# Widening the matmul-picked share of the edge gathers (conv1 and rational layers) and rescheduling its steps across the tensor, scalar and vector engines

A Trainium2 kernel in raw Bass, reviewed for correctness before it was run.

## The reference

~~~python
import numpy as np
import jax
import jax.numpy as jnp
def _softmax(x, axis=-1):
    return jax.nn.softmax(x, axis=axis)
def _gelu(x):
    return jax.nn.gelu(x, approximate=True)
def _silu(x):
    return jax.nn.silu(x)
def _sigmoid(x):
    return jax.nn.sigmoid(x)
def _layernorm(x, axis=-1, eps=1e-05):
    m = jnp.mean(x, axis=axis, keepdims=True)
    v = jnp.var(x, axis=axis, keepdims=True)
    return (x - m) / jnp.sqrt(v + eps)
def _scatter_add(tgt, idx, src, axis=0):
    return tgt.at[idx].add(src)
def _segment_sum(src, seg, n):
    return jax.ops.segment_sum(src, seg, n)
kernel_name = 'mk_gnn_preln_d4_gnn_r8_5d4e81'
def setup_inputs(seed: int=0):
    np.random.seed(seed)
    _w = jnp.asarray
    def _rec_inputs():
        import jax
        import jax.numpy as jnp
        _gk = jax.random.key(seed)
        x = -0.0009044 + 1 * jax.random.normal(jax.random.fold_in(_gk, 1), (12500, 16), jnp.float32)
        src = jax.random.randint(jax.random.fold_in(_gk, 2), (400000,), 0, 12500, jnp.int32)
        dst = jnp.minimum((12500 * jax.random.uniform(jax.random.fold_in(_gk, 3), (400000,)) ** 2.0).astype(jnp.int32), 99999)
        _o = jnp.argsort(dst, stable=True)
        src = src[_o]
        dst = dst[_o]
        edge_attr_16 = -0.00010739 + 0.99994 * jax.random.normal(jax.random.fold_in(_gk, 12), (400000, 16), jnp.float32)
        edge_attr_4 = -0.000192005 + 0.999979 * jax.random.normal(jax.random.fold_in(_gk, 13), (400000, 4), jnp.float32)
        edge_type_90 = jax.random.randint(jax.random.fold_in(_gk, 15), (400000,), 0, 90, jnp.int32)
        edge_weight = jax.random.uniform(jax.random.fold_in(_gk, 16), (400000,), jnp.float32, 0.0, 1)
        return (x, src, dst, edge_attr_16, edge_attr_4, edge_type_90, edge_weight)
    x, src, dst, edge_attr_16, edge_attr_4, edge_type_90, edge_weight = _rec_inputs()
    def _L0_gnn_setup():
        import jax, jax.numpy as jnp
        import numpy as np
        N_NODES = 12500
        N_EDGES = 400000
        F_IN, HID, F_OUT = (16, 64, 16)
        def gcn_conv(x, W, b, src, dst, n):
            x = x @ W
            loops = jnp.arange(n, dtype=src.dtype)
            s = jnp.concatenate([src, loops])
            d = jnp.concatenate([dst, loops])
            deg = jax.ops.segment_sum(jnp.ones_like(d, dtype=x.dtype), d, num_segments=n)
            dinv = jnp.where(deg > 0, jax.lax.rsqrt(deg), 0.0)
            norm = dinv[s] * dinv[d]
            out = jax.ops.segment_sum(x[s] * norm[:, None], d, num_segments=n)
            return out + b
        key = jax.random.key(seed)
        ks = jax.random.split(key, 6)
        x = jax.random.normal(ks[0], (N_NODES, F_IN), jnp.float32)
        edge_index = jax.random.randint(ks[1], (2, N_EDGES), 0, N_NODES, dtype=jnp.int32)
        W1 = jax.random.normal(ks[2], (F_IN, HID), jnp.float32) / np.sqrt(F_IN)
        b1 = jnp.zeros((HID,), jnp.float32)
        W2 = jax.random.normal(ks[3], (HID, F_OUT), jnp.float32) / np.sqrt(HID)
        b2 = jnp.zeros((F_OUT,), jnp.float32)
        return {'x': x, 'edge_index': edge_index, 'W1': W1, 'b1': b1, 'W2': W2, 'b2': b2}
    _L0_gnn_all = _L0_gnn_setup()
    _L0_gnn_in = {k: v for k, v in _L0_gnn_all.items() if k in ('W1', 'b1', 'W2', 'b2')}
    del _L0_gnn_all
    def _L1_gnn_setup():
        import jax, jax.numpy as jnp
        import numpy as np
        N, E, IN, OUT, R, B = (6250, 100000, 16, 16, 90, 30)
        key = jax.random.key(seed)
        ks = jax.random.split(key, 9)
        h = jax.random.normal(ks[0], (N, IN), dtype=jnp.float32)
        he = jax.random.normal(ks[1], (E, IN), dtype=jnp.float32)
        Ws = jax.random.normal(ks[2], (OUT, IN), dtype=jnp.float32) * 0.1
        Wa = jax.random.normal(ks[3], (1, 3 * OUT), dtype=jnp.float32) * 0.1
        weight = jax.random.normal(ks[4], (B, IN, OUT), dtype=jnp.float32) * 0.1
        w_comp = jax.random.normal(ks[5], (R, B), dtype=jnp.float32) * 0.1
        src = jax.random.randint(ks[6], (E,), 0, N)
        dst = jax.random.randint(ks[7], (E,), 0, N)
        rel_type = jax.random.randint(ks[8], (E,), 0, R)
        return {'h': h, 'he': he, 'Ws': Ws, 'Wa': Wa, 'weight': weight, 'w_comp': w_comp, 'src': src, 'dst': dst, 'rel_type': rel_type}
    _L1_gnn_all = _L1_gnn_setup()
    _L1_gnn_in = {k: v for k, v in _L1_gnn_all.items() if k in ('Ws', 'Wa', 'weight', 'w_comp')}
    del _L1_gnn_all
    def _L2_gnn_setup():
        import jax, jax.numpy as jnp
        import numpy as np
        N = 12500
        E = 125000
        IN_V = 16
        OUT_V = 16
        IN_E = 4
        EPS = 1e-05
        SLOPE = 0.01
        key = jax.random.key(seed)
        ks = jax.random.split(key, 9)
        v = jax.random.normal(ks[0], (N, IN_V), jnp.float32)
        e = jax.random.normal(ks[1], (E, IN_E), jnp.float32)
        edge_index = jax.random.randint(ks[2], (2, E), 0, N, jnp.int32)
        enet_w = jax.random.normal(ks[3], (IN_V * OUT_V, IN_E), jnp.float32) / np.sqrt(IN_E)
        enet_b = jax.random.normal(ks[4], (IN_V * OUT_V,), jnp.float32) * 0.01
        root = jax.random.normal(ks[5], (IN_V, OUT_V), jnp.float32) / np.sqrt(IN_V)
        bias = jax.random.normal(ks[6], (OUT_V,), jnp.float32) * 0.01
        gamma = jnp.ones((OUT_V,), jnp.float32) + 0.1 * jax.random.normal(ks[7], (OUT_V,), jnp.float32)
        beta = 0.1 * jax.random.normal(ks[8], (OUT_V,), jnp.float32)
        return {'v': v, 'e': e, 'edge_index': edge_index, 'enet_w': enet_w, 'enet_b': enet_b, 'root': root, 'bias': bias, 'gamma': gamma, 'beta': beta}
    _L2_gnn_all = _L2_gnn_setup()
    _L2_gnn_in = {k: v for k, v in _L2_gnn_all.items() if k in ('enet_w', 'enet_b', 'root', 'bias', 'gamma', 'beta')}
    del _L2_gnn_all
    def _L3_gnn_setup():
        import jax, jax.numpy as jnp
        import numpy as np
        N_NODES = 12500
        N_EDGES = 400000
        DIM = 16
        B, K, C, D, E, H = (0.1, 5.0, 1.0, 5.0, 0.9, 0.1)
        E_ = E
        key = jax.random.key(seed)
        k1, k2, k3, k4 = jax.random.split(key, 4)
        x = jax.random.uniform(k1, (N_NODES, DIM), dtype=jnp.float32)
        edge_src = jax.random.randint(k2, (N_EDGES,), 0, N_NODES, dtype=jnp.int32)
        edge_dst = jax.random.randint(k3, (N_EDGES,), 0, N_NODES, dtype=jnp.int32)
        edge_vals = jax.random.uniform(k4, (N_EDGES,), dtype=jnp.float32)
        return {'x': x, 'edge_src': edge_src, 'edge_dst': edge_dst, 'edge_vals': edge_vals}
    _L3_gnn_all = _L3_gnn_setup()
    _L3_gnn_in = {k: v for k, v in _L3_gnn_all.items() if k in ()}
    del _L3_gnn_all
    return {'x': x, 'src': src, 'dst': dst, 'edge_attr_16': edge_attr_16, 'edge_attr_4': edge_attr_4, 'edge_type_90': edge_type_90, 'edge_weight': edge_weight, 'L0_gnn_W1': _L0_gnn_in['W1'], 'L0_gnn_b1': _L0_gnn_in['b1'], 'L0_gnn_W2': _L0_gnn_in['W2'], 'L0_gnn_b2': _L0_gnn_in['b2'], 'L1_gnn_Ws': _L1_gnn_in['Ws'], 'L1_gnn_Wa': _L1_gnn_in['Wa'], 'L1_gnn_weight': _L1_gnn_in['weight'], 'L1_gnn_w_comp': _L1_gnn_in['w_comp'], 'L2_gnn_enet_w': _L2_gnn_in['enet_w'], 'L2_gnn_enet_b': _L2_gnn_in['enet_b'], 'L2_gnn_root': _L2_gnn_in['root'], 'L2_gnn_bias': _L2_gnn_in['bias'], 'L2_gnn_gamma': _L2_gnn_in['gamma'], 'L2_gnn_beta': _L2_gnn_in['beta']}
def reference(x, src, dst, edge_attr_16, edge_attr_4, edge_type_90, edge_weight, L0_gnn_W1, L0_gnn_b1, L0_gnn_W2, L0_gnn_b2, L1_gnn_Ws, L1_gnn_Wa, L1_gnn_weight, L1_gnn_w_comp, L2_gnn_enet_w, L2_gnn_enet_b, L2_gnn_root, L2_gnn_bias, L2_gnn_gamma, L2_gnn_beta):
    import jax
    import jax.numpy as jnp
    def _L0_gnn_ref(x, edge_index, W1, b1, W2, b2):
        import jax, jax.numpy as jnp
        import numpy as np
        N_NODES = 12500
        N_EDGES = 400000
        F_IN, HID, F_OUT = (16, 64, 16)
        def gcn_conv(x, W, b, src, dst, n):
            x = x @ W
            loops = jnp.arange(n, dtype=src.dtype)
            s = jnp.concatenate([src, loops])
            d = jnp.concatenate([dst, loops])
            deg = jax.ops.segment_sum(jnp.ones_like(d, dtype=x.dtype), d, num_segments=n)
            dinv = jnp.where(deg > 0, jax.lax.rsqrt(deg), 0.0)
            norm = dinv[s] * dinv[d]
            out = jax.ops.segment_sum(x[s] * norm[:, None], d, num_segments=n)
            return out + b
        n = x.shape[0]
        src, dst = (edge_index[0], edge_index[1])
        h = jax.nn.relu(gcn_conv(x, W1, b1, src, dst, n))
        return gcn_conv(h, W2, b2, src, dst, n)
    def _L1_gnn_ref(h, he, Ws, Wa, weight, w_comp, src, dst, rel_type):
        import jax, jax.numpy as jnp
        import numpy as np
        N, E, IN, OUT, R, B = (6250, 100000, 16, 16, 90, 30)
        n_nodes, in_dim = h.shape
        num_bases, _, out_dim = weight.shape
        num_rels = w_comp.shape[0]
        V = weight.reshape(in_dim, num_bases, out_dim)
        W_rel = jnp.matmul(w_comp, V).reshape(num_rels, in_dim, out_dim)
        h_src = h[src]
        z_src = h_src @ Ws.T
        z_dst = h[dst] @ Ws.T
        z_e = he @ Ws.T
        e = jnp.concatenate([z_src, z_e, z_dst], axis=1) @ Wa.T
        msg = jnp.einsum('ei,eio->eo', h_src, W_rel[rel_type]) * e
        h_out = jax.ops.segment_sum(msg, dst, num_segments=n_nodes)
        return h_out
    def _L2_gnn_ref(v, e, edge_index, enet_w, enet_b, root, bias, gamma, beta):
        import jax, jax.numpy as jnp
        import numpy as np
        N = 12500
        E = 125000
        IN_V = 16
        OUT_V = 16
        IN_E = 4
        EPS = 1e-05
        SLOPE = 0.01
        n = v.shape[0]
        src, dst = (edge_index[0], edge_index[1])
        w = (e @ enet_w.T + enet_b).reshape(-1, IN_V, OUT_V)
        msg = jnp.einsum('ei,eio->eo', v[src], w)
        summed = jax.ops.segment_sum(msg, dst, num_segments=n)
        cnt = jax.ops.segment_sum(jnp.ones((msg.shape[0],), v.dtype), dst, num_segments=n)
        out = summed / jnp.clip(cnt, 1.0)[:, None]
        out = out + v @ root + bias
        mu = out.mean(axis=0)
        var = out.var(axis=0)
        out = gamma * (out - mu) * jax.lax.rsqrt(var + EPS) + beta
        return jnp.where(out >= 0, out, SLOPE * out)
    def _L3_gnn_ref(x, edge_src, edge_dst, edge_vals):
        import jax, jax.numpy as jnp
        import numpy as np
        N_NODES = 12500
        N_EDGES = 400000
        DIM = 16
        B, K, C, D, E, H = (0.1, 5.0, 1.0, 5.0, 0.9, 0.1)
        E_ = E
        n = x.shape[0]
        f = B + x * (1.0 - x / K) * (x / C - 1.0)
        xi = x[edge_src]
        xj = x[edge_dst]
        msg = edge_vals[:, None] * xi * xj / (D + E_ * xi + H * xj)
        f = f + jax.ops.segment_sum(msg, edge_src, num_segments=n)
        return f
    edge_index = jnp.stack([src, dst])
    h = jnp.maximum(_layernorm(x, axis=-1), 0.0)
    x = x + _L0_gnn_ref(h, edge_index, L0_gnn_W1, L0_gnn_b1, L0_gnn_W2, L0_gnn_b2)
    h = jnp.maximum(_layernorm(x, axis=-1), 0.0)
    x = x + _L1_gnn_ref(h, edge_attr_16, L1_gnn_Ws, L1_gnn_Wa, L1_gnn_weight, L1_gnn_w_comp, src, dst, edge_type_90)
    h = jnp.maximum(_layernorm(x, axis=-1), 0.0)
    x = x + _L2_gnn_ref(h, edge_attr_4, edge_index, L2_gnn_enet_w, L2_gnn_enet_b, L2_gnn_root, L2_gnn_bias, L2_gnn_gamma, L2_gnn_beta)
    h = jnp.maximum(_layernorm(x, axis=-1), 0.0)
    x = x + _L3_gnn_ref(h, src, dst, edge_weight)
    return x
_drawn_inputs = setup_inputs
def setup_inputs(seed=0):
    import zlib
    import numpy as np
    out = dict(_drawn_inputs(seed))
    spreads = {'L0_gnn_b1': (0.0, 0.1), 'L0_gnn_b2': (0.0, 0.1)}
    factors = {'L2_gnn_enet_b': 8.0, 'L2_gnn_bias': 8.0}
    for name, (base, spread) in spreads.items():
        noise = np.random.default_rng([zlib.crc32(name.encode()), seed]).standard_normal(out[name].shape)
        drawn = base * np.exp(spread * noise) if base else spread * noise
        out[name] = jnp.asarray(drawn.astype(out[name].dtype))
    for name, factor in factors.items():
        out[name] = (out[name] * factor).astype(out[name].dtype)
    return out
~~~

## The kernel before

This version passed the check below.

Parts that the change does not touch are left out, as marked.

~~~python
from contextlib import ExitStack
import concourse.bass as bass
from concourse import mybir
ALU = mybir.AluOpType
ACT = mybir.ActivationFunctionType
AX = mybir.AxisListType
F32 = mybir.dt.float32
F16 = mybir.dt.float16
BF16 = mybir.dt.bfloat16
I32 = mybir.dt.int32
P = 128
F = 16
TILES = 25
WIN = 4
DENSE = {"conv1": 2, "rat": 2}
FPB = 4
FAR = 2.0 ** 100
PADDED = TILES + 1
NOWHERE = 200
PAIR_ORDER = (0, 0, 1, 0, 2, 1, 1, 2)
MATE_ORDER = (0, 1, 0, 2, 0, 1, 2, 1)
GROUP = 4
COPIES = 5
PARTS = 3
BANK = 512
EPS = 1e-5
SLOPE = 0.01
FB, FK, FC, FD, FE, FH = 0.1, 5.0, 1.0, 5.0, 0.9, 0.1
def build_program(nc, x, src, dst, edge_attr_16, edge_attr_4, edge_type_90, edge_weight, gcn_w1, gcn_b1, gcn_w2,
                  gcn_b2, rel_ws, rel_wa, rel_weight, rel_comp, net_w, net_b, net_root, net_bias, net_gamma,
                  net_beta, out):
    N = x.shape[0]
    E = src.shape[0]
    CE = P * TILES
    CHUNKS = E // CE
    NWIN = (N + P - 1) // P
    NGRP = (NWIN + GROUP - 1) // GROUP
    NW = NGRP * GROUP
    NROW = NW * P
    AW = NW + WIN
    LAST = N - (NWIN - 1) * P
    HID = gcn_w1.shape[1]
    BASES = rel_weight.shape[0]
    RELS = rel_comp.shape[0]
    KE = edge_attr_4.shape[1]
    RW = F + 1
    RPB = BANK // RW
    RBANKS = RELS // RPB
    NETW = (KE + 1) * F
    NODEW = NETW + F
    assert NW == 4 * TILES
    assert E == CE * CHUNKS and CHUNKS % 2 == 1 and RELS == RPB * RBANKS and TILES % COPIES == 0
    PAIRS = CHUNKS // 2
    SPAN = WIN * P
    def land(name):
        return 16 * (TILES - DENSE.get(name, 0))
    tab1 = nc.dram_tensor("tab1", [NROW, F], F32).ap()
    tab2 = nc.dram_tensor("tab2", [NROW, F], F32).ap()
    tab_rel = nc.dram_tensor("tab_rel", [NROW * RELS, RW], F32).ap()
    tab_net = nc.dram_tensor("tab_net", [NROW, NETW], F32).ap()
    tab3 = nc.dram_tensor("tab3", [NROW, F], F32).ap()
    rel_index = nc.dram_tensor("rel_index", [E], I32).ap()
    w_rel_flat = nc.dram_tensor("w_rel_flat", [RELS * F * F], F32).ap()
    meta_dram = nc.dram_tensor("meta_dram", [CHUNKS, 4], I32).ap()
    base_dram = nc.dram_tensor("base_dram", [CHUNKS], F32).ap()
    sums = [nc.dram_tensor(f"sums{k}", [N + P, F], F32).ap() for k in range(COPIES)]
# ... lines 67 to 73 left out
    with ctx:
        def sb(name, shape, dt=F32):
            return ctx.enter_context(nc.sbuf_tensor(name, shape, dt))
        def sem(name):
            return ctx.enter_context(nc.semaphore(name))
# ... lines 79 to 100 left out
        earlier = sb("earlier", [P, P], BF16)
        identity_b = sb("identity_b", [P, P], BF16)
        identity = sb("identity", [P, P])
        ones_f = sb("ones_f", [P, P])
# ... lines 105 to 124 left out
        h_stack = hot_flat.rearrange("p (w q f) -> p w q f", w=NW, q=P // F)
        near_hot = sb("near_hot", [P, max(DENSE.values()), 2, P], BF16)
        near_int = sb("near_int", [P, 2, max(DENSE.values())], I32)
        near_b = sb("near_b", [P, 2, max(DENSE.values())], BF16)
        near_mask = sb("near_mask", [P, FPB, NWIN], BF16)
        unused = sb("unused", [P, FPB, NWIN])
        hot_t = hot_flat.rearrange("p (w e) -> p w e", w=WIN)
        net_parts = dst_row[0:F, :].bitcast(BF16)[:, 0:PARTS * NODEW].rearrange("i (q n) -> i q n", q=PARTS)
        mat_parts = dst_row[0:F, :].bitcast(BF16)[:, 0:PARTS * RELS * RW].rearrange("i (q n) -> i q n", q=PARTS)
        LOW = PAIR_ORDER.index(2) * F
        equal = own[:, :, :].rearrange("p w f -> p (w f)").bitcast(BF16)[:, 0:CE].rearrange("p (j q) -> p j q", q=P)
        part_sum = sb("part_sum", [P, WIN, 2 * F])
        src_row = [sb(f"src_row{s}", [P, CE], I32) for s in range(2)]
        near_table = {"conv1": src_row[0][:, :].bitcast(BF16),
                      "rat": acc[:, :, :].rearrange("p w f -> p (w f)").bitcast(BF16)}
        near_table = {n: t[:, 0:PARTS * F * AW].rearrange("p (q w) -> p q w", w=AW) for n, t in near_table.items()}
        int_c = dst_row[:, 0:CHUNKS * TILES]
# ... lines 142 to 179 left out
        pass_ps = ctx.enter_context(nc.psum_tensor("pass_ps", [P, BANK], F32))
        turn_ps = ctx.enter_context(nc.psum_tensor("turn_ps", [P, BANK], F32))
        big_ps = [ctx.enter_context(nc.psum_tensor(f"big_ps{k}", [P, RBANKS, BANK], F32)) for k in range(2)]
        stack_ps = [t[:, 0:P // 2].bitcast(BF16) for t in (turn_ps, pass_ps)]
        near_banks = {"conv1": [big_ps[0][:, b, :] for b in range(3)] + [big_ps[1][:, 0, :]],
                      "rat": [big_ps[0][:, b, :] for b in range(3)] + [pass_ps[:, :]]}
        pool_turns = sem("pool_turns")
        near_table_ready = {n: sem(f"near_table_ready_{n}") for n in DENSE}
        consts = sem("consts")
        in_x = sem("in_x")
# ... lines 190 to 209 left out
        table_out = [sem(f"table_out{k}") for k in range(5)]
        hot_ready = {s: sem(f"hot_ready_{s}") for s in ("conv1", "conv2", "rel", "net", "rat")}
        pass_done = {s: sem(f"pass_done_{s}") for s in hot_ready}
        gathering = ("conv1", "conv2", "rel", "net", "rat")
        index_in = {s: [sem(f"index_in_{s}{k}") for k in range(2)] for s in gathering}
        gathered = {s: [sem(f"gathered_{s}{k}") for k in range(2)] for s in gathering}
        rows_free = {s: [sem(f"rows_free_{s}{k}") for k in range(2)] for s in gathering}
        attr_in = {s: [sem(f"attr_in_{s}{k}") for k in range(2)] for s in ("rel", "net")}
        near_split = {n: sem(f"near_split_{n}") for n in DENSE}
        near_rows_ps = {n: sem(f"near_rows_ps_{n}") for n in DENSE}
        near_hot_ready = {n: sem(f"near_hot_ready_{n}") for n in DENSE}
        near_ready = {n: [sem(f"near_ready_{n}{b}") for b in range(F // FPB)] for n in DENSE}
        near_free = {n: [sem(f"near_free_{n}{b}") for b in range(F // FPB)] for n in DENSE}
        picked = {n: [sem(f"picked_{n}{k}") for k in range(2)] for n in DENSE}
        src_row_in = [sem(f"src_row_in{k}") for k in range(2)]
        equal_ready = sem("equal_ready")
# ... lines 226 to 273 left out
        def _(sp):
# ... lines 275 to 330 left out
            def feed(name, index_of, attr_of=None, width=F):
                def body(c, s, use):
                    sp.wait_ge(rows_free[name][s], use + 1)
                    sp.dma_start(index[s][:, :], by_chunk(index_of)[bass.ds(c, 1), :, :]
                                 .rearrange("a p j -> (a p) j")).then_inc(index_in[name][s], 16)
                    if attr_of is not None:
                        sp.dma_start(attr[s][:, :, 0:width], attr_of.rearrange("(c p j) k -> c p j k", p=P, j=TILES)
                                     [bass.ds(c, 1), :, :, :].rearrange("a p j k -> (a p) j k"))\
                            .then_inc(attr_in[name][s], 16)
                chunks(sp, body)
            table(0, tab1)
            feed("conv1", src)
            table(1, tab2)
            feed("conv2", src)
# ... lines 345 to 364 left out
            def feed_rational(c, s, use):
                sp.wait_ge(rows_free["rat"][s], use + 1)
                sp.dma_start(index[s][:, :], by_chunk(src)[bass.ds(c, 1), :, :]
                             .rearrange("a p j -> (a p) j")).then_inc(index_in["rat"][s], 16)
                sp.dma_start(weight[s][:, :], by_chunk(edge_weight)[bass.ds(c, 1), :, :]
                             .rearrange("a p j -> (a p) j")).then_inc(weight_in[s], 16)
# ... lines 371 to 388 left out
        def _(pool):
# ... lines 390 to 409 left out
            pool.affine_select(out=identity[:, :], in_=identity[:, :], compare_op=ALU.not_equal, fill=1.0, base=0,
                               pattern=[[-1, P]], channel_multiplier=1)
            pool.memset(identity_b[:, :], 0.0)
            pool.drain()
            pool.affine_select(out=identity_b[:, :], in_=identity_b[:, :], compare_op=ALU.not_equal, fill=1.0, base=0,
                               pattern=[[-1, P]], channel_multiplier=1)
            pool.drain().then_inc(consts, 1)
            def alone():
                pool.sem_inc(pool_turns, 1)
            def gather(name, table, width, number):
                pool.wait_ge(table_out[number], 16)
                def body(c, s, use):
                    pool.wait_ge(index_in[name][s], use * 16 + 16)
                    pool.wait_ge(rows_free[name][s], use + 1)
                    alone()
                    for j in range(TILES - DENSE.get(name, 0)):
                        pool.indirect_dma_start(
                            out=rows[s][:, j, 0:width], out_offset=None, in_=table,
                            in_offset=bass.IndirectOffsetOnAxis(ap=index[s][:, j:j + 1], axis=0),
                        ).then_inc(gathered[name][s], 16)
                chunks(pool, body)
            gather("conv1", tab1, F, 0)
            gather("conv2", tab2, F, 1)
            gather("rel", tab_rel, RW, 2)
# ... lines 434 to 436 left out
            def gather_sources(s, use):
                pool.wait_ge(index_in["rat"][s], use * 16 + 16)
                pool.wait_ge(rows_free["rat"][s], use + 1)
                alone()
                for j in range(TILES - DENSE["rat"]):
                    pool.indirect_dma_start(
                        out=rows[s][:, j, 0:F], out_offset=None, in_=tab3,
                        in_offset=bass.IndirectOffsetOnAxis(ap=index[s][:, j:j + 1], axis=0),
                    ).then_inc(gathered["rat"][s], 16)
            def scatter(c, s, use, first=False):
                pool.wait_ge(scat_ready[s], use + 1)
                for j in range(TILES):
                    k = j % COPIES
                    if not (first and j < COPIES):
                        pool.wait_ge(scattered[k], c * (16 * TILES // COPIES) + 16 * (j // COPIES))
                    alone()
# ... lines 453 to 469 left out
        def _(act):
# ... lines 471 to 474 left out
            def turn(name, i):
# ... lines 476 to 478 left out
                act.wait_ge(turned_ps_ready[name], i + 1)
                act.activation(turned[:, :, :].rearrange("k w r -> k (w r)"), turn_ps[0:F, :], ACT.Copy)
                act.drain().then_inc(turned_ready[name], 1)
            def pick(name):
                dense = DENSE[name]
                for b in range(F // FPB):
                    act.sem_inc(near_free[name][b], 1)
                def body(c, s, use):
                    act.wait_ge(rows_free[name][s], use + 1)
                    for d in range(dense):
                        for b in range(F // FPB):
                            act.wait_ge(near_ready[name][b], c * dense + (d + 1))
                            for f in range(FPB):
                                act.activation(unused[:, f, :], near_banks[name][b][:, f * NWIN:(f + 1) * NWIN],
                                               ACT.Relu, accum_out=rows[s][:, TILES - dense + d,
                                                                           b * FPB + f:b * FPB + f + 1])
                            act.drain().then_inc(near_free[name][b], 1)
                    act.drain().then_inc(picked[name][s], 1)
                chunks(act, body)
            root(1)
            root(2)
            pick("conv1")
            act.wait_ge(node_ready, 1)
            act.wait_ge(in_small, 16 * (13 + KE))
# ... lines 503 to 521 left out
            take_turned("rel", 1, 0)
            def empty(i, more=True):
                for s in range(2):
                    act.wait_ge(rows_ready["rel"][s], i + 1)
# ... lines 526 to 529 left out
                    act.drain().then_inc(rel_copied[s], 1)
                    if more:
                        take_turned("rel", s, i + 1)
            with act.Fori(0, NW // 2 - 1) as i:
                empty(i)
            empty(NW // 2 - 1, more=False)
            root(4)
            act.wait_ge(node_ready, 3)
            take_turned("net", 0, 0)
            take_turned("net", 1, 0)
            with act.Fori(0, NW // 2 - 1) as i:
                for s in range(2):
                    act.wait_ge(rows_ready["net"][s], i + 1)
                    take_turned("net", s, i + 1)
            act.wait_ge(bn_ready, 3)
            act.activation(scale[:, :], col_sum[:, :], ACT.Sqrt)
            act.drain().then_inc(root_done, 1)
            root(5)
            pick("rat")
        @block.tensor
        def _(pe):
            pe.wait_ge(consts, 1)
            pe.wait_ge(setup_pe, 1)
            pe.matmul(turn_ps[0:CHUNKS, 0:1], before[0:CHUNKS, 0:CHUNKS], passes_f[:, :], start=True, stop=True)
            pe.drain().then_inc(setup_pe, 1)
            pe.wait_ge(in_small, 16 * (13 + KE))
            pe.wait_ge(setup_pe, 3)
            pe.matmul(big_ps[0][0:RELS, 0, 0:F * F], comp[:, :], bases[:, :, :].rearrange("b i o -> b (i o)"),
                      start=True, stop=True)
            for t in range(3):
                pe.matmul(big_ps[0][:, 1, t * F:t * F + F], wa_wide[:, t, :], ws[:, :], start=(t == 0), stop=(t == 2),
                          skip_group_check=True)
            pe.matmul(big_ps[0][0:F, 2, 0:1], ws[:, :], wa[:, 0:1], start=True, stop=True)
            pe.drain().then_inc(setup_pe, 1)
            pe.wait_ge(meta_in, 32)
            def near_rows(name, c):
                dense = DENSE[name]
                pe.wait_ge(near_split[name], c + 1)
                for d in range(0, dense, 2):
                    if d:
                        pe.wait_ge(near_hot_ready[name], c * (dense // 2) + d // 2)
                    for e in range(2):
                        for q in range(2):
                            at = (2 * e + q) * P
                            pe.matmul(turn_ps[:, at:at + P], near_b[:, q, d + e:d + e + 1].broadcast_to([P, P]),
                                      identity_b[:, :], start=(e == 0 and q == 0), stop=(e == 1 and q == 1),
                                      skip_group_check=True)
                    pe.drain().then_inc(near_rows_ps[name], 1)
                pe.wait_ge(near_hot_ready[name], (c + 1) * (dense // 2))
            def near(name, c, tiles):
                for d in tiles:
                    for b in range(F // FPB):
                        pe.wait_ge(near_free[name][b], c * DENSE[name] + (d + 1))
                        out = near_banks[name][b][:, 0:FPB * NWIN]
                        for q in range(PARTS):
                            pe.matmul(out, near_hot[:, d, 0, :],
                                      near_table[name][:, q * F + b * FPB:q * F + (b + 1) * FPB, 0:NWIN],
                                      start=(q == 0), stop=False)
                        pe.matmul(out, near_hot[:, d, 1, :], near_mask[:, :, :], start=False, stop=True)
                        pe.drain().then_inc(near_ready[name][b], 1)
            def sum_windows(name, width):
                def body(c, more):
                    if more:
                        near_rows(name, c + 1)
                        near(name, c + 1, range(DENSE[name]))
                    passes = pe.value_load(meta_row[0:1, bass.ds(c * 4 + 1, 1)], min_val=1, max_val=NWIN)
                    first = pe.value_load(meta_row[0:1, bass.ds(c * 4 + 2, 1)], min_val=0, max_val=NWIN * CHUNKS)
                    with pe.Fori(0, passes) as k:
                        pe.wait_ge(hot_ready[name], first + k + 1)
                        for j in range(TILES):
                            for w in range(WIN):
                                rhs = parts_view(width)[:, j * PARTS * width:(j + 1) * PARTS * width]
                                n = rhs.shape[1]
                                pe.matmul(pass_ps[:, w * n:w * n + n], hot[:, j, w * P:w * P + P], rhs,
                                          start=(j == 0 and w == 0), stop=(j == TILES - 1),
                                          skip_group_check=True)
                        pe.drain().then_inc(pass_done[name], 1)
                if name in DENSE:
                    pe.wait_ge(near_table_ready[name], 1)
                    near_rows(name, 0)
                    near(name, 0, range(DENSE[name]))
                    with pe.Fori(0, CHUNKS - 1) as c:
                        body(c, True)
                    body(CHUNKS - 1, False)
                else:
                    with pe.Fori(0, CHUNKS) as c:
                        body(c, False)
            def turn(name, i):
                pe.wait_ge(staged[name], i + 1)
                for w in range(GROUP):
                    pe.transpose(turn_ps[0:F, w * P:w * P + P], stage[:, w, :], identity[:, :])
                pe.drain().then_inc(turned_ps_ready[name], 1)
                pe.wait_ge(turned_ready[name], i + 1)
            def degrees(c, s, use, first=False):
                pe.wait_ge(place_ready[s], use + 1)
                for j in range(TILES):
                    pe.matmul(pass_ps[:, 0:NWIN], hot_place(s)[:, :, j], hot_window(s)[:, :, j],
                              start=(first and s == 0 and j == 0), stop=True, skip_group_check=True)
                pe.drain().then_inc(degree_done[s], 1)
            chunks_after_first(pe, degrees)
            sum_windows("conv1", F)
            with pe.Fori(0, NGRP) as i:
                turn("hidden", i)
                pe.matmul(big_ps[0][0:HID, 0, :], w1[:, :], turned[:, :, :].rearrange("k w r -> k (w r)"),
                          start=True, stop=True)
                pe.drain().then_inc(hid_ps_ready, 1)
# ... lines 636 to 641 left out
            def turn_stack(name, s, i):
                pe.transpose(stack_ps[s], h_stack[:, bass.ds(i * 2 + s, 1), :, :].rearrange("p a q f -> p (a q f)"),
                             identity_b[:, :])
                pe.drain().then_inc(stack_ps_ready[name][s], 1)
            def product(name, copied, stack, low, banks, width):
                def pair(i, more=True):
                    for s in range(2):
                        pe.wait_ge(stack_ready[name][s], i + 1)
# ... lines 650 to 652 left out
                                      stack[:, b * width:(b + 1) * width], start=True, stop=False)
                        for b in range(banks):
                            pe.matmul(big_ps[s][:, b, 0:width], turned_b[s][LOW:LOW + F, :],
                                      low[LOW:LOW + F, b * width:(b + 1) * width], start=False, stop=True)
                        pe.drain().then_inc(rows_ready[name][s], 1)
                        if more:
                            turn_stack(name, s, i + 1)
                pe.wait_ge(mat_stacked[name], 16 * (len(MATE_ORDER) + 1))
                turn_stack(name, 0, 0)
                turn_stack(name, 1, 0)
                with pe.Fori(0, NW // 2 - 1) as i:
                    pair(i)
                pair(NW // 2 - 1, more=False)
            pe.wait_ge(node_ready, 2)
            product("rel", rel_copied, rel_stack, rel_low, RBANKS, RPB * RW)
            sum_windows("rel", 2 * F)
            pe.wait_ge(node_ready, 3)
            product("net", net_copied, net_stack, net_low, 1, NODEW)
            sum_windows("net", F)
            for k in range(2):
                pe.wait_ge(bn_ready, k + 1)
                pe.matmul(turn_ps[:, 0:F], ones_f[:, :], col_sum[:, :], start=True, stop=True)
                pe.drain().then_inc(bn_sum, 1)
            width = PARTS * F
            per = BANK // width
            def rational(c, more):
                if more:
                    near_rows("rat", c + 1)
                    near("rat", c + 1, range(1))
                low = pe.value_load(meta_row[0:1, bass.ds(c * 4, 1)], min_val=0, max_val=NWIN - 1)
                passes = pe.value_load(meta_row[0:1, bass.ds(c * 4 + 1, 1)], min_val=1, max_val=NWIN)
                before_c = pe.value_load(meta_row[0:1, bass.ds(c * 4 + 2, 1)], min_val=0, max_val=NWIN * CHUNKS)
                with pe.Fori(0, passes) as k:
                    place = nc.s_assert_within(low + k * WIN, 0, NW, skip_runtime_bounds_check_because=
                                               "a pass begins at a window that the chunk touches")
                    pe.wait_ge(hot_ready["rat"], before_c + k + 1)
                    for j in range(TILES):
                        b, a = j // per, j % per
                        for w in range(WIN):
                            pe.matmul(big_ps[1][:, b, a * width:(a + 1) * width],
                                      hot_t[:, w, j:CE:TILES],
                                      near_table["rat"][:, :, bass.ds(place + w, 1)].rearrange("p f a -> p (f a)"),
                                      start=(a == 0 and w == 0), stop=(w == WIN - 1), skip_group_check=True)
                    pe.drain().then_inc(pass_done["rat"], 1)
                if more:
                    near("rat", c + 1, range(1, DENSE["rat"]))
                pe.wait_ge(equal_ready, c + 1)
                for j in range(TILES):
                    b, a = j // per, j % per
                    pe.matmul(big_ps[1][:, b, a * width:(a + 1) * width], equal[:, j, :],
                              parts_view(F)[:, j * width:(j + 1) * width],
                              start=(a == 0), stop=(a == per - 1 or j == TILES - 1), skip_group_check=True)
                pe.drain().then_inc(equal_done, 1)
            pe.wait_ge(near_table_ready["rat"], 1)
            near_rows("rat", 0)
            near("rat", 0, range(DENSE["rat"]))
            with pe.Fori(0, CHUNKS - 1) as c:
                rational(c, True)
            rational(CHUNKS - 1, False)
        @block.vector
        def _(dve):
            dve.memset(xs[:, NWIN - 1:NW, :], 0.0)
            dve.drain().then_inc(setup, 1)
            dve.memset(acc[:, :, :], 0.0)
            dve.drain().then_inc(zeroed, 1)
            dve.wait_ge(in_dst, 16)
            dve.tensor_copy(dst_f[:, :], int_a)
            dve.drain().then_inc(setup, 1)
            dve.wait_ge(in_span, 16)
            dve.tensor_reduce(span[:, 0:1], span_in, AX.X, ALU.min)
            dve.tensor_reduce(span[:, 1:2], span_in, AX.X, ALU.max)
            dve.memset(meta[:, :], 0)
            dve.drain()
            shift = P.bit_length() - 1
            dve.tensor_scalar(span[:, 2:4], span[:, 0:2], shift, None, ALU.logical_shift_right)
            dve.drain()
            dve.tensor_copy(meta[:, 0:1], span[:, 2:3])
            dve.tensor_scalar(base_f[:, :], span[:, 2:3], float(P), None, ALU.mult)
            dve.tensor_tensor(span[:, 0:1], span[:, 3:4], span[:, 2:3], ALU.subtract)
            dve.drain()
            dve.tensor_scalar(span[:, 1:2], span[:, 0:1], float(WIN), None, ALU.add)
            dve.drain()
# ... lines 735 to 738 left out
            dve.wait_ge(setup_pe, 2)
            dve.tensor_copy(meta[:, 2:3], turn_ps[0:CHUNKS, 0:1])
            dve.drain().then_inc(setup, 1)
            dve.wait_ge(in_srctype, 32)
# ... lines 743 to 837 left out
                    at = acc[:, bass.ds(place, WIN), 0:width]
                    dve.tensor_tensor(at, at, part_sum[:, :, 0:width], ALU.add)
                    dve.drain()
            def clear_sums(width):
                dve.memset(acc[:, :, 0:width], 0.0)
                dve.drain()
            def split_table(name, of):
                t = near_table[name]
                dve.memset(t[:, :, NW:AW], 0.0)
                hi, mid, lo = (t[:, q * F:(q + 1) * F, 0:NW].rearrange("p f w -> p w f") for q in range(PARTS))
                dve.tensor_copy(hi, of)
                dve.drain()
                dve.tensor_tensor(tmp[:, :, :], of, hi, ALU.subtract)
                dve.drain()
                dve.tensor_copy(mid, tmp[:, :, :])
                dve.drain()
                dve.tensor_tensor(lo, tmp[:, :, :], mid, ALU.subtract)
                dve.drain().then_inc(near_table_ready[name], 1)
            def near_sources(name, c, s, use):
                dense = DENSE[name]
                last = index[s][:, TILES - dense:TILES]
                dve.wait_ge(index_in[name][s], use * 16 + 16)
                dve.tensor_scalar(near_int[:, 0, 0:dense], last, P - 1, None, ALU.bitwise_and)
                dve.tensor_scalar(near_int[:, 1, 0:dense], last, shift, None, ALU.logical_shift_right)
                dve.drain()
                dve.tensor_copy(near_b[:, :, 0:dense], near_int[:, :, 0:dense])
                dve.drain().then_inc(near_split[name], 1)
                for d in range(0, dense, 2):
                    dve.wait_ge(near_rows_ps[name], c * (dense // 2) + (d // 2 + 1))
                    dve.tensor_scalar(near_hot[:, d:d + 2, :, :].rearrange("p d q e -> p (d q e)"), turn_ps[:, :],
                                      node_ids[:, 0:1], None, ALU.is_equal)
                    dve.drain().then_inc(near_hot_ready[name], 1)
            def chunks_and_next(body):
                with dve.Fori(0, PAIRS) as i:
                    body(i * 2, 0, i, i)
                    body(i * 2 + 1, 1, i, i + 1)
                body(CHUNKS - 1, 0, PAIRS, None)
            def edges(name, width, message):
                for s in range(2):
                    dve.sem_inc(rows_free[name][s], 1)
                if name in DENSE:
                    near_sources(name, 0, 0, 0)
                def body(c, s, use, next_use=None):
                    if name in DENSE:
                        dve.wait_ge(picked[name][s], use + 1)
                        if next_use is not None:
                            near_sources(name, c + 1, 1 - s, next_use)
                    dve.wait_ge(gathered[name][s], use * land(name) + land(name))
                    message(s, use)
                    dve.drain().then_inc(rows_free[name][s], 1)
                    passes_of(name, c, width)
                if name in DENSE:
                    chunks_and_next(body)
                else:
                    chunks(dve, body)
            def plain(s, use):
                split(rows[s][:, :, 0:F], F)
            dve.wait_ge(in_x, 32)
            norm(1)
            dve.wait_ge(meta_in, 32)
            dve.wait_ge(relidx_out, 16)
            def places(c, s, use, first=False):
                if not first:
                    dve.wait_ge(degree_done[s], use)
                for to, of, n in ((hot_place(s), dst_place, P), (hot_window(s), dst_window, NWIN)):
                    dve.tensor_tensor(to, counting[:, 0:n, :], of[:, bass.ds(c, 1), :].broadcast_to([P, n, PADDED]),
                                      ALU.is_equal)
                dve.drain().then_inc(place_ready[s], 1)
            chunks_after_first(dve, places)
            dve.memset(deg[:, :], 0.0)
            for s in range(2):
                dve.wait_ge(degree_done[s], PAIRS + 1 - s)
            dve.drain()
            dve.tensor_copy(deg[:, 0:NWIN], pass_ps[:, 0:NWIN])
            dve.drain()
# ... lines 913 to 918 left out
            dve.drain().then_inc(table_ready, 1)
            dve.tensor_copy(near_mask[:, :, :], iota_span[:, 0:NWIN].unsqueeze(1).broadcast_to([P, FPB, NWIN]))
            dve.drain()
            dve.tensor_scalar(unused[:, :, :], near_mask[:, :, :], node_ids[:, 0:1], None, ALU.is_equal)
            dve.drain()
            dve.tensor_scalar(near_mask[:, :, :], unused[:, :, :], -1.0, FAR, ALU.add, ALU.mult)
            split_table("conv1", g[:, :, :])
            dve.wait_ge(zeroed, 2 + 48 * COPIES)
            edges("conv1", F, plain)
            dve.tensor_tensor(g[:, :, :], g[:, :, :], acc[:, 0:NW, 0:F], ALU.add)
            dve.drain()
# ... lines 930 to 1042 left out
            over_nodes(1)
            dve.tensor_scalar(mean[:, :], turn_ps[:, 0:F], 1.0 / N, None, ALU.mult)
            dve.drain()
            dve.tensor_tensor(tmp[:, :, :], tmp[:, :, :], per_feature(mean[:, :]), ALU.subtract)
# ... lines 1047 to 1051 left out
            over_nodes(2)
            dve.tensor_scalar(col_sum[:, :], turn_ps[:, 0:F], 1.0 / N, EPS, ALU.mult, ALU.add)
            dve.drain().then_inc(bn_ready, 1)
            dve.wait_ge(root_done, 4 + 1)
# ... lines 1056 to 1081 left out
            dve.tensor_tensor(xs[:, :, :], xs[:, :, :], own[:, :, :], ALU.add)
            split_table("rat", h[:, :, :])
            for s in range(2):
                dve.sem_inc(rows_free["rat"][s], 1)
            dve.sem_inc(dst_row_free, 1)
            per = BANK // (PARTS * F)
            def tile_rows(ps, to):
                for b in range((TILES + per - 1) // per):
                    n = min(per, TILES - b * per)
                    dve.tensor_reduce(to[:, b * per:b * per + n, :], ps[:, b, 0:n * PARTS * F]
                                      .rearrange("p (a q f) -> p a f q", a=n, q=PARTS), AX.X, ALU.add)
            def targets(c):
                passes = dve.value_load(meta_row[0:1, bass.ds(c * 4 + 1, 1)], min_val=1, max_val=NWIN)
                before_c = dve.value_load(meta_row[0:1, bass.ds(c * 4 + 2, 1)], min_val=0, max_val=NWIN * CHUNKS)
                dve.wait_ge(dst_row_in, c * 16 + 16)
                dve.memset(xj[:, :, :], 0.0)
                dve.tensor_tensor(node_of[:, :], node_ids[:, :], base_all[:, bass.ds(c, 1)].broadcast_to([P, WIN]),
                                  ALU.add)
                dve.drain()
                with dve.Fori(0, passes) as k:
                    for w in range(WIN):
                        dve.tensor_scalar(hot_t[:, w, :], dst_row[:, :], node_of[:, w:w + 1], None, ALU.is_equal)
                    dve.drain().then_inc(hot_ready["rat"], 1)
                    dve.tensor_scalar(node_of[:, :], node_of[:, :], float(SPAN), None, ALU.add)
                    dve.wait_ge(pass_done["rat"], before_c + k + 1)
                    tile_rows(big_ps[1], rest[:, :, 0:F])
                    dve.drain()
                    dve.tensor_tensor(xj[:, :, :], xj[:, :, :], rest[:, :, 0:F], ALU.add)
                    dve.drain()
                dve.drain().then_inc(dst_row_free, 1)
            def rational(c, s, use, next_use, first=False):
                dve.wait_ge(picked["rat"][s], use + 1)
                if next_use is not None:
                    near_sources("rat", c + 1, 1 - s, next_use)
                targets(c)
                dve.wait_ge(gathered["rat"][s], use * land("rat") + land("rat"))
                dve.wait_ge(weight_in[s], use * 16 + 16)
                xi = rows[s][:, :, 0:F]
                den, top = work[:, :, 0:F], work[:, :, F:2 * F]
                dve.tensor_scalar(den, xi, FE, FD, ALU.mult, ALU.add)
                dve.tensor_tensor(top, xi, xj[:, :, :], ALU.mult)
                dve.drain()
                dve.scalar_tensor_tensor(out=den, in0=xj[:, :, :], scalar=FH, in1=den, op0=ALU.mult, op1=ALU.add)
                dve.tensor_tensor(top, top, weight[s][:, :].unsqueeze(2)
                                  .broadcast_to([P, TILES, F]), ALU.mult)
                dve.drain()
                dve.reciprocal(msg[:, :, 0:F], den)
                dve.drain()
                dve.tensor_tensor(msg[:, :, 0:F], msg[:, :, 0:F], top, ALU.mult)
                dve.drain()
                split(msg[:, :, 0:F], F)
                dve.wait_ge(src_row_in[s], use * 16 + 16)
                dve.tensor_tensor(equal, src_row[s][:, :].rearrange("q (p j) -> q j p", j=TILES),
                                  index[s][:, :].unsqueeze(2).broadcast_to([P, TILES, P]), ALU.is_equal)
                dve.drain().then_inc(equal_ready, 1)
                before_row = src_row[s][:, 0:CE // 2].bitcast(BF16).rearrange("p (j q) -> p j q", q=P)
                dve.tensor_tensor(before_row, equal,
                                  earlier[:, :].unsqueeze(1).broadcast_to([P, TILES, P]), ALU.mult)
                dve.drain()
                dve.tensor_reduce(seen[:, :], before_row, AX.X, ALU.add)
                dve.drain()
                dve.tensor_scalar(seen[:, :], seen[:, :], 0.5, None, ALU.is_gt)
                dve.tensor_scalar(score[:, :], index[s][:, :], -1.0, spare[:, 0:1], ALU.mult, ALU.add)
                dve.drain()
                dve.tensor_tensor(score[:, :], score[:, :], seen[:, :], ALU.mult)
                dve.drain()
                if not first:
                    for k in range(COPIES):
                        dve.wait_ge(scattered[k], (c - 1) * (16 * TILES // COPIES))
                dve.tensor_tensor(scat_index[s][:, :], score[:, :], index[s][:, :], ALU.add)
                dve.drain().then_inc(rows_free["rat"][s], 1)
                dve.wait_ge(equal_done, c + 1)
                tile_rows(big_ps[1], scat[s])
                dve.drain().then_inc(scat_ready[s], 1)
            near_sources("rat", 0, 0, 0)
            rational(0, 0, 0, 0, first=True)
            rational(1, 1, 0, 1, first=True)
# ... lines 1159 to 1168 left out
_INS = ['x', 'src', 'dst', 'edge_attr_16', 'edge_attr_4', 'edge_type_90', 'edge_weight', 'L0_gnn_W1', 'L0_gnn_b1',
        'L0_gnn_W2', 'L0_gnn_b2', 'L1_gnn_Ws', 'L1_gnn_Wa', 'L1_gnn_weight', 'L1_gnn_w_comp', 'L2_gnn_enet_w',
        'L2_gnn_enet_b', 'L2_gnn_root', 'L2_gnn_bias', 'L2_gnn_gamma', 'L2_gnn_beta']
def kernel(**inputs):
# ... lines 1173 to 1177 left out
    for name in _INS:
        a = np.ascontiguousarray(inputs[name])
        arrays[f"in_{name}"] = a
        args.append(nc.dram_tensor(f"in_{name}", a.shape, mybir.dt.from_np(a.dtype), kind="ExternalInput").ap())
    result = nc.dram_tensor("out_x", inputs["x"].shape, F32, kind="ExternalOutput").ap()
# ... lines 1183 to 1186 left out
~~~

## The change

More of each chunk's source rows are to come from one-hot matmuls against an on-chip table instead of indirect DMAs: three tiles of 25 in conv1 and six in the rational layer, where both had two. The row-broadcast rounds are generalised to an odd tile count. The extra matmuls are spread around the window passes and the equality product so that the scalar engine can keep up. The vector engine prepares the next chunk's one-hots as soon as the tensor engine has finished with the current ones, and waits for the picked rows only where it reads them.

~~~diff
--- before.py
+++ after.py
@@ -11,9 +11,9 @@
 P = 128
 F = 16
 TILES = 25
 WIN = 4
-DENSE = {"conv1": 2, "rat": 2}
+DENSE = {"conv1": 3, "rat": 6}
 FPB = 4
 FAR = 2.0 ** 100
 PADDED = TILES + 1
 NOWHERE = 200
@@ -564,19 +564,21 @@
             pe.wait_ge(meta_in, 32)
             def near_rows(name, c):
                 dense = DENSE[name]
                 pe.wait_ge(near_split[name], c + 1)
+                rounds = (dense + 1) // 2
                 for d in range(0, dense, 2):
                     if d:
-                        pe.wait_ge(near_hot_ready[name], c * (dense // 2) + d // 2)
-                    for e in range(2):
+                        pe.wait_ge(near_hot_ready[name], c * rounds + d // 2)
+                    tiles = min(2, dense - d)
+                    for e in range(tiles):
                         for q in range(2):
                             at = (2 * e + q) * P
                             pe.matmul(turn_ps[:, at:at + P], near_b[:, q, d + e:d + e + 1].broadcast_to([P, P]),
-                                      identity_b[:, :], start=(e == 0 and q == 0), stop=(e == 1 and q == 1),
+                                      identity_b[:, :], start=(e == 0 and q == 0), stop=(e == tiles - 1 and q == 1),
                                       skip_group_check=True)
                     pe.drain().then_inc(near_rows_ps[name], 1)
-                pe.wait_ge(near_hot_ready[name], (c + 1) * (dense // 2))
+                pe.wait_ge(near_hot_ready[name], (c + 1) * rounds)
             def near(name, c, tiles):
                 for d in tiles:
                     for b in range(F // FPB):
                         pe.wait_ge(near_free[name][b], c * DENSE[name] + (d + 1))
@@ -590,9 +592,9 @@
             def sum_windows(name, width):
                 def body(c, more):
                     if more:
                         near_rows(name, c + 1)
-                        near(name, c + 1, range(DENSE[name]))
+                        near(name, c + 1, range(2))
                     passes = pe.value_load(meta_row[0:1, bass.ds(c * 4 + 1, 1)], min_val=1, max_val=NWIN)
                     first = pe.value_load(meta_row[0:1, bass.ds(c * 4 + 2, 1)], min_val=0, max_val=NWIN * CHUNKS)
                     with pe.Fori(0, passes) as k:
                         pe.wait_ge(hot_ready[name], first + k + 1)
@@ -603,8 +605,10 @@
                                 pe.matmul(pass_ps[:, w * n:w * n + n], hot[:, j, w * P:w * P + P], rhs,
                                           start=(j == 0 and w == 0), stop=(j == TILES - 1),
                                           skip_group_check=True)
                         pe.drain().then_inc(pass_done[name], 1)
+                    if more:
+                        near(name, c + 1, range(2, DENSE[name]))
                 if name in DENSE:
                     pe.wait_ge(near_table_ready[name], 1)
                     near_rows(name, 0)
                     near(name, 0, range(DENSE[name]))
@@ -677,9 +681,9 @@
             per = BANK // width
             def rational(c, more):
                 if more:
                     near_rows("rat", c + 1)
-                    near("rat", c + 1, range(1))
+                    near("rat", c + 1, range(2))
                 low = pe.value_load(meta_row[0:1, bass.ds(c * 4, 1)], min_val=0, max_val=NWIN - 1)
                 passes = pe.value_load(meta_row[0:1, bass.ds(c * 4 + 1, 1)], min_val=1, max_val=NWIN)
                 before_c = pe.value_load(meta_row[0:1, bass.ds(c * 4 + 2, 1)], min_val=0, max_val=NWIN * CHUNKS)
                 with pe.Fori(0, passes) as k:
@@ -694,16 +698,18 @@
                                       near_table["rat"][:, :, bass.ds(place + w, 1)].rearrange("p f a -> p (f a)"),
                                       start=(a == 0 and w == 0), stop=(w == WIN - 1), skip_group_check=True)
                     pe.drain().then_inc(pass_done["rat"], 1)
                 if more:
-                    near("rat", c + 1, range(1, DENSE["rat"]))
+                    near("rat", c + 1, range(2, 4))
                 pe.wait_ge(equal_ready, c + 1)
                 for j in range(TILES):
                     b, a = j // per, j % per
                     pe.matmul(big_ps[1][:, b, a * width:(a + 1) * width], equal[:, j, :],
                               parts_view(F)[:, j * width:(j + 1) * width],
                               start=(a == 0), stop=(a == per - 1 or j == TILES - 1), skip_group_check=True)
                 pe.drain().then_inc(equal_done, 1)
+                if more:
+                    near("rat", c + 1, range(4, DENSE["rat"]))
             pe.wait_ge(near_table_ready["rat"], 1)
             near_rows("rat", 0)
             near("rat", 0, range(DENSE["rat"]))
             with pe.Fori(0, CHUNKS - 1) as c:
@@ -862,12 +868,16 @@
                 dve.drain()
                 dve.tensor_copy(near_b[:, :, 0:dense], near_int[:, :, 0:dense])
                 dve.drain().then_inc(near_split[name], 1)
                 for d in range(0, dense, 2):
-                    dve.wait_ge(near_rows_ps[name], c * (dense // 2) + (d // 2 + 1))
-                    dve.tensor_scalar(near_hot[:, d:d + 2, :, :].rearrange("p d q e -> p (d q e)"), turn_ps[:, :],
+                    tiles = min(2, dense - d)
+                    dve.wait_ge(near_rows_ps[name], c * ((dense + 1) // 2) + (d // 2 + 1))
+                    dve.tensor_scalar(near_hot[:, d:d + tiles, :, :].rearrange("p d q e -> p (d q e)"),
+                                      turn_ps[:, 0:2 * tiles * P],
                                       node_ids[:, 0:1], None, ALU.is_equal)
                     dve.drain().then_inc(near_hot_ready[name], 1)
+            def near_used(name, c):
+                dve.wait_ge(near_ready[name][F // FPB - 1], c * DENSE[name] + DENSE[name])
             def chunks_and_next(body):
                 with dve.Fori(0, PAIRS) as i:
                     body(i * 2, 0, i, i)
                     body(i * 2 + 1, 1, i, i + 1)
@@ -878,11 +888,12 @@
                 if name in DENSE:
                     near_sources(name, 0, 0, 0)
                 def body(c, s, use, next_use=None):
                     if name in DENSE:
+                        if next_use is not None:
+                            near_used(name, c)
+                            near_sources(name, c + 1, 1 - s, next_use)
                         dve.wait_ge(picked[name][s], use + 1)
-                        if next_use is not None:
-                            near_sources(name, c + 1, 1 - s, next_use)
                     dve.wait_ge(gathered[name][s], use * land(name) + land(name))
                     message(s, use)
                     dve.drain().then_inc(rows_free[name][s], 1)
                     passes_of(name, c, width)
@@ -1109,12 +1120,13 @@
                     dve.tensor_tensor(xj[:, :, :], xj[:, :, :], rest[:, :, 0:F], ALU.add)
                     dve.drain()
                 dve.drain().then_inc(dst_row_free, 1)
             def rational(c, s, use, next_use, first=False):
-                dve.wait_ge(picked["rat"][s], use + 1)
                 if next_use is not None:
+                    near_used("rat", c)
                     near_sources("rat", c + 1, 1 - s, next_use)
                 targets(c)
+                dve.wait_ge(picked["rat"][s], use + 1)
                 dve.wait_ge(gathered["rat"][s], use * land("rat") + land("rat"))
                 dve.wait_ge(weight_in[s], use * 16 + 16)
                 xi = rows[s][:, :, 0:F]
                 den, top = work[:, :, 0:F], work[:, :, F:2 * F]
~~~

## The check

The check is the build for the chip, then a run in the instruction-level simulator with its race detector on. The run must end, and the outputs must be finite and agree with the reference within bounds. The ways it can end:

A. it passes
B. a data race: two accesses to the same memory (SBUF, PSUM or DRAM) that nothing orders, a PSUM bank conflict among them
C. a semaphore race: a wait that different increments can meet, or an increment or clear that is not ordered with a wait and can change what the wait sees
D. deadlock or hang: instructions wait on each other for ever, whether the build finds the cycle, the simulator stops, or the run times out
E. NaN or inf turns up in an output or on the way
F. wrong values: finite, but they differ from the reference by more than the check allows
G. a read of memory that was never written or still holds another tile's data, or an access out of bounds
H. the build refuses the kernel: no space, an operand or instruction that the hardware rules do not allow, or a check of the builder such as low-precision accumulation
I. the chip stops the program with an error

## The review, before the run

**`near_hot`, the riskiest buffer.** It has one copy. DVE writes it in `near_sources`, PE reads it in `near`. Before, `picked` ordered the rewrite. Now `near_used` waits for `near_ready[name][F // FPB - 1]` at `c * DENSE[name] + DENSE[name]`.
- PE adds one to bank 3 per (chunk, d), so after chunk c the count is (c+1)·3 or (c+1)·6, exactly the wait.
- Bank 3 is last in the `b` loop and the increment sits on `pe.drain()`, so every earlier read of `near_hot` is finished.
- ACT never reads `near_hot`, so dropping `picked` here loses nothing.

**`turn_ps` and `near_b` rounds.** With `rounds = (dense + 1) // 2`, conv1 has 2 and rat has 3.
- PE waits `near_hot_ready` at c·rounds + d//2 before reusing `turn_ps`, and at (c+1)·rounds at the end.
- DVE waits `near_rows_ps` at c·rounds + d//2 + 1. Each side increments once per round, so chunk 1 of rat runs 4, 5, 6 on both.
- conv1's odd round writes columns 0:256, and DVE reads `turn_ps[:, 0:2 * tiles * P]`, the same 256. Nothing stale or unwritten is read.
- The first matmul of a round has `start=True`; later ones find cleared bits and overwrite disjoint columns.

**`near_banks`.** PE waits `near_free` at c·dense + d + 1. ACT gives one credit at the start and one per (c, d), so the bank is reused only after ACT's drain. The ranges cover each d once and in order: 0–1 and 2 for conv1; 0–1, 2–3 and 4–5 for rat. Rat's near banks are `big_ps[0]` and `pass_ps`; passes and the equality product use `big_ps[1]`. Conv1's passes use `pass_ps`, which is not a conv1 near bank. The moved matmuls meet no open accumulation group.

**Deadlock, rat.**
- DVE in `rational(c)` needs PE's near(c, 4–5), which PE runs after `equal_done` of c−1. DVE supplied `equal_ready` for c−1 in its previous call.
- That near work needs ACT to consume chunk c, which needs `rows_free[s]` from chunk c−2, or the initial `sem_inc` for chunks 0 and 1.
- PE's near(c+1, 0–3) before the equality product of c needs ACT on chunk c+1, hence `rows_free[1-s]` from c−1, already given.
- `near_sources(c+1)` needs `index_in[1-s]`, which SP issues on that same credit. DVE already needed this index before `targets(c)` in the old order.

**Deadlock, conv1.** near(c, 2) follows the passes of c−1, which DVE has completed before `near_used(c)`. The last chunk passes `next_use=None` and `more=False`, so nothing is left waiting.

**Rows.** ACT fills tiles 22–24 (conv1) or 19–24 (rat); Pool gathers the rest. `land` gives 352 and 304 per use, matching 22 and 19 DMAs of 16. DVE still waits `picked` and `gathered` before reading; `targets` does not touch `rows`. No semaphore gains a second incrementing engine.

**Shapes.** `near_hot`, `near_int` and `near_b` scale with `max(DENSE.values())`, now 6. Slices `d:d+tiles` reach index 6 at most. The `near_table` aliases do not depend on `DENSE`.

**Numerics.** The added tiles use the same three-part bf16 split. ReLU with the −2^100 mask needs nonnegative tables; rat's is post-ReLU `h`, while conv1's `g` is set in omitted lines and served the previous version.

**Least trust: on-chip space.** `near_hot` grows from 1024 to 3072 bytes per partition. The heavy aliasing (`acc`, `own`, `src_row`, `dst_row`) hints at a tight budget; the Trainium skill's SBUF page gives about 208 KiB usable per partition. Some allocations are not shown. More distinct register-valued wait expressions on ACT (six per body, twelve per loop) are a smaller worry.

Chances: A 82, B 4, C 2, D 4, E 1, F 1, G 1, H 5, I 0.

Forecast: A.

## The result

The version passed the check.

## Which parts matter

Each of these was run through the same check:

- the change without its part at lines 568 to 578 (from `for d in range(0, dense, 2):`) of the kernel before: read memory that it had not written, or went out of bounds ("RuntimeError: Attempt to read data for sbuf tensor near_b (id: 53) accessed memory that's uninitialized")
- the change without its part at lines 882 to 1117 (from `dve.wait_ge(picked[name][s], use + 1)`) of the kernel before: passed the check

## Why

**Row-broadcast rounds (`near_rows`).** conv1 now has three dense tiles, so its second round (`d` = 2) holds only one.
- The line that keeps PE inside written data is `tiles = min(2, dense - d)` with `for e in range(tiles):`.
- `near_b` has room for six columns, but for conv1 DVE writes only `near_b[:, :, 0:dense]`, columns 0 to 2.
- Without the part at lines 568 to 578 the check fails with "Attempt to read data for sbuf tensor near_b (id: 53) accessed memory that's uninitialized". The old `for e in range(2)` reaches `near_b[:, q, 3:4]` at `d` = 2, `e` = 1 of chunk 0. The rational layer has six tiles, an even number, and would not show it.

**Round counts.** `rounds = (dense + 1) // 2` gives 2 for conv1 and 3 for rat. DVE uses the same `c * ((dense + 1) // 2) + (d // 2 + 1)`.
- For chunk 1 of rat, DVE waits for 4, 5, 6 on `near_rows_ps`. PE waits for 4 and 5 between rounds and 6 at the end on `near_hot_ready`.
- The old `dense // 2` would give 1 for conv1, so PE's final wait for chunk 0 would pass after one of two rounds. The reduced run left out this count together with the tile bound and stopped at the unwritten read. The count alone was not run.

**`turn_ps`.** A short round writes columns 0:256, and `turn_ps[:, 0:2 * tiles * P]` reads the same 256. Only the round's first matmul has `start=True`; the others write disjoint columns. The Trainium skill's page "PSUM — Partial Sum Buffer" gives this as one of two working idioms for groups that share a bank.

**Reuse of the single `near_hot`.** `near_used` waits for the last bank's count, (c+1)·3 or (c+1)·6, and each increment sits on a PE drain. That is sufficient, but it is not the only order.
- DVE writes `near_hot` for chunk c+1 only after `near_rows_ps` shows a round of c+1.
- In PE's code `near_rows(name, c + 1)` stands after every `near` of chunk c: before the loop for chunk 0, in the previous body otherwise. That round ends in its own drain.
- `near_b` is covered too, because DVE has already seen the last `near_rows_ps` of chunk c.

With the part at lines 882 to 1117 left out, the old order returns: `picked` first, then `near_sources`. That version passes. The new DVE order is therefore not needed for correctness. The new order without `near_used` was not run; by the code it would still be ordered.

**Later `picked` wait.** `targets(c)` touches neither `rows` nor `picked`. The wait still stands before `xi = rows[s][:, :, 0:F]` in rat and before `message(s, use)` in conv1. Moving it below those reads would race with ACT's `accum_out` (not run).

**Split PE work.** `range(2)` with `range(2, DENSE[name])`, and `range(2)`, `range(2, 4)`, `range(4, DENSE["rat"])`, cover each tile once and in order. This matches ACT's order and `near_free` at `c * DENSE[name] + (d + 1)`. A skipped or repeated tile would break those counts (not run).

**No cycle.** In rat, PE's near(c+1, 0–3) stands before its equality product of chunk c. ACT needs `rows_free[1-s]` to drain those tiles, and DVE gives that credit in chunk c−1, or by the initial `sem_inc`.

**Gather counts.** `land` gives 352 and 304, which match 22 and 19 DMAs of 16.

**Not settled.** No timing is shown, so nothing says whether the spread or the earlier `near_sources` gains anything. The other PE and DVE parts were not left out one at a time.

## On a chip

The ordering of `turn_ps` and the near banks between engines rests on semaphores attached to drains. The Trainium skill's PSUM page accepts a drain as a completion signal and says that two engines meeting in one bank and quadrant raise an error; a chip run was not shown. Speed on the chip is open too, since no run above measures it.

## The review in hindsight

The forecast was right. The deciding step was counting rounds and columns for the odd tile count: "`rounds = (dense + 1) // 2`, conv1 has 2 and rat has 3" and "conv1's odd round writes columns 0:256, and DVE reads ... the same 256". The reduced run, with the old pair loop, fails in that odd round, though at its read of `near_b`.

There are two gaps. The review called `near_hot` the riskiest buffer and rightly found `near_used` sufficient, but it let that wait alone carry the order: "Before, `picked` ordered the rewrite. Now `near_used` waits". It did not credit the other wait that stands before the write, `dve.wait_ge(near_rows_ps[name], ...)`. PE raises that only after draining all of `near` for the previous chunk. So by the code the order holds without `near_used` or `picked`. The run with the old DVE order restored passes without `near_used`, but it keeps `picked` before the rewrite, so it does not test that.

The review also treated the short round mainly as a matter of `turn_ps`. For `near_b` it checked only that slices stay within six columns, not that conv1 writes just three of them. The column that the old inner loop would have read is within bounds and unwritten. The space worry was put fairly as a worry; the build accepted the larger `near_hot`.

## What to carry to other kernels

When a loop that works in pairs gets an odd count, check the last round on both sides of the handshake: which columns are written, which are read, and whether the round count is rounded up everywhere. A buffer sized for the largest user can hold columns that a smaller user never writes, so being within bounds is not enough. Before crediting a new wait with an order, follow the later waits on the same path; here, by the code, the wait on `near_rows_ps` gives the same order, though no run tried it without both `near_used` and `picked`.
